# Graph attention layer with edge features, segment softmax and normalised output

A Trainium2 kernel in raw Bass, and a series of changes to it. Each change is traced through the code, then its result is given.

The kernel takes 200000 edges in 49 chunks of 16 groups of 256, with buffers such as `gat`, `elh`, `edge` and `bt` doubled by chunk parity. GpSimd gathers source rows into `gat`, the tensor engine turns edge attributes into `pt`, and the vector engine's `make_e` copies score columns into `elh` and adds rows and attributes into `edge`. The tensor engine gathers the attention scores in `sT_ps` through `bond_scores`, `near_scores` and `far_scores`; the vector engine finds each segment's maximum by forward and backward scans, and the scalar engine takes exponentials. The weights are multiplied into a one-hot window, the tensor engine sums `edge` through that window, the sums are added into `acc`, and blocks of nodes are then normalised and stored. Every hand-over between engines and DMAs is a counted semaphore written by hand.

## The inputs

The reference program's inputs, by name, type and shape:

~~~text
x: float32 [12500, 64]
src: int32 [200000]
dst: int32 [200000]
edge_attr_64: float32 [200000, 64]
L0_gnn_W: float32 [64, 128]
L0_gnn_attn_l: float32 [2, 64]
L0_gnn_attn_r: float32 [2, 64]
L0_gnn_bn_gamma: float32 [64]
L0_gnn_bn_beta: float32 [64]
~~~

## The kernel

This version passes the check below. Parts that the changes do not touch are left out, as marked.

~~~python
import concourse.bass as bass
from concourse import mybir
from contextlib import ExitStack
N, E, F, H = 12500, 200000, 64, 2
P = 128
EPP = 2
GROUP = P * EPP
WIN = 32
CG = 16
CT = CG * EPP
NQ = 4
GQ, TQ = CG // NQ, CT // NQ
RAW = 2
LEAD = 5
CHUNK = CG * GROUP
OC = P // CG
NCH = -(-E // CHUNK)
NGR = -(-E // GROUP)
NGP = NCH * CG
RP = 112
RG = NGP // RP
assert RP * RG == NGP
FULL = E // GROUP
TAIL = E - FULL * GROUP
assert FULL + 1 == NGR
FH = F + H
NB4 = 4
NOG = -(-NCH // OC)
OWC = H * OC * NB4
EPAD = NGP * GROUP
NACC = N + WIN
NP_, NB = 125, 100
assert NP_ * NB == N
PS = (0, 112, 125)
EW_ROWS = 12512
F1 = F + 1
BIG = 1.0e37
NEG_SLOPE, LN_EPS, BN_EPS = 0.2, 1e-5, 1e-5
BP = 96
GT = 125
SROW = H + H * (F + 1)
assert E % GT == 0 and N % GT == 0
NR = 2
ZBL = NP_ * NR
NZ = N // ZBL
assert NZ * ZBL == N
LAG = 2
BN6 = 6
PRE = NZ - 6
NH = N // EPP
ROW_BUFS = 4
ROW_FIRST = NCH - 1
BATCH = 16
BATCHES = (3, 2)
ROW_SPAN, ROW_SHARE = 8, 5
COL_G = 12
COL_FIRST = NCH
COL_BUFS = 4
COL_BATCH = 32
COL_BATCHES = (6, 1)
COL_ROUND = sum(COL_BATCHES)
def col_tiles(c):
    if c < COL_FIRST:
        return []
    return [(j, COL_G) for j in range(1 if c % 4 == 1 or c == NCH - 1 else EPP)]
def cols_upto(c):
    return sum(len(col_tiles(i)) for i in range(c + 1))
def col_batches_upto(c):
    n = cols_upto(c) * P // COL_BATCH
    return n - n // COL_ROUND, n // COL_ROUND
# ... lines 71 to 77 left out
ROW_CHUNKS = [c for c in range(NCH) if row_tiles(c)]
def rows_of_tile(c, j, g):
    return min(P, E - (c * CG + g) * GROUP - j * P)
def rows_due(n):
    return sum(rows_of_tile(c, *row_tiles(c)[0]) for c in ROW_CHUNKS[n % ROW_BUFS:n + 1:ROW_BUFS])
ZIN = NZ - 1
def z_upto(c):
    return max(0, min(c - LAG + 1 + 2 * (c == NCH - 1), ZIN))
def gnn_kernel(nc, x, src, dst, ea, w_l, gb_l, src_l, src_q, src_c, dst_l, dst_pad, dst_n, dst_r, base_l, base_q, base_o, ea_t, out):
    f32, i32, u8 = mybir.dt.float32, mybir.dt.int32, mybir.dt.uint8
    ALU, ACT, AX = mybir.AluOpType, mybir.ActivationFunctionType, mybir.AxisListType
    def view(ap, dims, off=0):
        return bass.AP(ap.tensor, ap.offset + off, [list(ap.ap[0])] + [list(d) for d in dims])
    with ExitStack() as ctx:
        def sb(name, shape, dt=f32):
            return ctx.enter_context(nc.sbuf_tensor(name, shape, dt))
        def sem(name):
            return ctx.enter_context(nc.semaphore(name))
        h_tab = nc.dram_tensor("h_tab", (N, FH), f32, kind="Internal").ap()
        er_tab = nc.dram_tensor("er_tab", ((EW_ROWS + WIN) * H,), f32, kind="Internal").ap()
        hT_tab = nc.dram_tensor("hT_tab", (F, N), f32, kind="Internal").ap()
        state_tab = nc.dram_tensor("state_tab", (N, SROW), f32, kind="Internal").ap()
        acc = sb("acc", [P, H, NACC])
        accf = acc[:, :, :].rearrange("p h n -> p (h n)")
        GS, ES, BS = CT * FH, CT * F1, CG // 2 * GROUP
        XR = GS + ES + BS
# ... lines 104 to 110 left out
        Z_IN = NZ - 5
        HALF = F // H
        CP = P - HALF
# ... lines 114 to 149 left out
        sdif = sb("sdif", [R2, GROUP])
        pT = sb("pT", [R2, GROUP])
        drow_i = sb("drow_i", [R2, GROUP + 2], i32)
        pen = sb("pen", [R2, GROUP + 1])
        pen_first = sb("pen_first", [R2, GROUP])
        pen_last = sb("pen_last", [R2, GROUP])
        lanes = sb("lanes", [P, max(3 * GROUP, NGP)])
        scans = lanes[0:R2, 0:2 * GROUP]
        fw, bw = scans[:, 0:GROUP], scans[:, GROUP:2 * GROUP]
        mx = lanes[0:R2, 2 * GROUP:3 * GROUP]
        bases = lanes[BP:BP + 1, 0:NGP].bitcast(i32)
        TAILC, HEADC, CONNF, LINKF, CONNB, LINKB = range(6)
        ends = sb("ends", [R2, 6, R2])
        rows = sb("rows", [R2, 6, R2])
        tail_in = sb("tail_in", [1, H, CG + 1])
        head_in = sb("head_in", [1, H, CG + 1])
        carry = sb("carry", [R2, 2, R2])
        cin, cout = (carry[0:1, i, :].rearrange("p (h g) -> p h g", h=H) for i in range(2))
        cc = sb("cc", [R2, 2, R2])
# ... lines 169 to 180 left out
        BOTH, MU, AVG, DEV, VAR, STD, SCALE, SHIFT = (slice(a, b) for a, b in ((0, 2), (2, 3), (3, 4), (4, 5), (5, 6), (6, 7),
# ... lines 182 to 184 left out
        GW = GROUP + 1
# ... lines 186 to 214 left out
        CLEAR = [(taken[0], H * NACC), (0, NB * F), (NB * F, 2 * NB * F), (2 * NB * F, taken[0])]
# ... lines 216 to 233 left out
        pt = [ctx.enter_context(nc.psum_tensor(f"pt{i}", [P, 512], f32)) for i in range(2)]
        p_s = ctx.enter_context(nc.psum_tensor("p_s", [P, 512], f32))
        p_m = ctx.enter_context(nc.psum_tensor("p_m", [P, 512], f32))
        p_r = ctx.enter_context(nc.psum_tensor("p_r", [P, 512], f32))
        p_q = ctx.enter_context(nc.psum_tensor("p_q", [P, 512], f32))
        po = [ctx.enter_context(nc.psum_tensor(f"po{i}", [P, 512], f32)) for i in range(2)]
# ... lines 240 to 252 left out
        QS = [(0, 24), (24, 48), (48, 72), (72, 100)]
        TURN = [(0, 2)] + [(b, b + 4) for b in range(2, NZ, 4)]
        assert TURN[-1][1] == NZ
        AFF = [(0, 2), (2, 6), (6, 10), (10, 18), (18, 26), (26, 38), (38, NZ)]
        OUT = [(0, 2), (2, 6), (6, 14), (14, 22), (22, 30), (30, 38), (38, 46), (46, NZ)]
# ... lines 258 to 263 left out
        drw_in = sem("drw_in")
        bases_in = sem("bases_in")
        bt_in = [sem(f"bt_in{i}") for i in range(2)]
        near_in = sem("near_in")
        drow_in = sem("drow_in")
        gat_in = [[sem(f"gat_in{q}_{k}") for k in range(NQ)] for q in range(2)]
        htab_in = sem("htab_in")
        ertab_in = sem("ertab_in")
        offs_in = sem("offs_in")
        offs_ok = sem("offs_ok")
        rows_in = [sem(f"rows_in{i}") for i in range(ROW_BUFS)]
        coffs_in = sem("coffs_in")
        coffs_ok = sem("coffs_ok")
# ... lines 277 to 368 left out
        r_kept = sem("r_kept")
        def base_regs(c, g0, g1, which=mybir.EngineType.DVE):
            return list(nc.values_load_multi_w_load_instructions(
                bases[0:1, c * CG + g0:c * CG + g1], engines=[which], min_val=0, max_val=N,
                skip_runtime_bounds_check_because="bases was clamped to [0, N] when it was made")[1])
        def groups_in(c):
            return min(CG, NGR - c * CG)
# ... lines 376 to 379 left out
        def sum_home(c, g):
            if c < NCH - 1:
                return po[g // 8], (g % 8) * H * WIN
            return (po[0], po[1], pt[1], p_s)[g // 4], (g % 4) * H * WIN
        SUMS = 2 * (NCH - 1) + len(sums_of(NCH - 1))
        def tiles_of(c, k):
            return [(j, g) for g in range(k * GQ, (k + 1) * GQ) for j in range(EPP)
                    if (c * CG + g) * GROUP + j * P < E
                    and (j, g) not in row_tiles(c) + col_tiles(c)]
# ... lines 389 to 393 left out
        assert len(col_batches) <= COL_ROUND * (NCH - COL_FIRST)
        def col_regs(c, o0, o1, which):
            return nc.values_load_multi_w_load_instructions(
                coffs[c:c + 1, o0:o1], engines=[which], min_val=0, max_val=N - 1,
                skip_runtime_bounds_check_because="src and dst hold numbers of nodes")[1]
        h_bytes = h_tab.rearrange("n f -> (n f)").bitcast(u8)
        def gathers_upto(c, k):
            return sum(len(tiles_of(i, k)) for i in range(c % 2, c + 1, 2))
        def if_flag(eng, which):
# ... lines 403 to 405 left out
        def z_bank(b):
            return {NZ - 4: po[0], NZ - 3: pt[0], NZ - 1: po[0]}.get(b, p_q)
        assert z_upto(NCH - 2) == NZ - 4
        def z_turned(b):
            return z_bank(b)[:, NR * H * F1:NR * H * F1 + NP_]
        def z_seen(c):
            return list(range(z_upto(c - 2), z_upto(c - 1)))
        HT = [(i, min(i + 4, NB // EPP)) for i in range(0, NB // EPP, 4)]
        HT_OF = [[n for n, (i, _) in enumerate(HT) if b0 <= i * EPP < b1] for b0, b1 in QS]
# ... lines 415 to 419 left out
        def ht_bank(n):
            return view(pt[n % 2][:, :], [[NP_, 4], [1, NP_]])
        ENG = mybir.EngineType
# ... lines 423 to 425 left out
        def _(sp):
            sp.dma_start(srcI[:, 0:RAW], src_l[:, 0:RAW]).then_inc(src0_in, 16)
            sp.dma_start(srcI[:, RAW:NCH], src_l[:, RAW:NCH]).then_inc(src_in, 16)
            sp.dma_start(drw_i[0:RP], bass.AP(dst_pad.tensor, 1, [[GROUP, RP], [RP * GROUP, RG], [1, GW]])).then_inc(drw_in, 16)
            def load_bond(c):
                if c >= 2:
                    sp.wait_ge(bond_turned, NQ * (c - 1))
                    sp.wait_ge(bond_scored, c - 1)
                sp.dma_start(bt[c % 2], ea_t[c]).then_inc(bt_in[c % 2], 16)
# ... lines 435 to 442 left out
            sp.dma_start(bases[:, :], base_l.rearrange("(p e) -> p e", p=1)).then_inc(bases_in, 16)
            sp.dma_start(base_b, bass.AP(base_l.tensor, 0, [[0, P], [1, NGP]])).then_inc(base_in, 16)
            for a in range(CG // NB4):
                sp.dma_start(base_4[a * WIN:(a + 1) * WIN].rearrange("p c b -> p (c b)"),
                             bass.AP(base_q.tensor, a * NCH * NB4, [[0, WIN], [1, NCH * NB4]])).then_inc(base_in, 16)
            sp.dma_start(rel_i[:, :], dst_l[:, :]).then_inc(dst_in, 16)
            load_dst(0)
# ... lines 450 to 453 left out
            for n, (i0, i1) in enumerate(HT):
                sp.wait_ge(hT_ok, n + 1)
                for b in range(EPP):
                    sp.dma_start(hT_tab[:, b * NH + i0 * NP_:b * NH + i1 * NP_].rearrange("f (i p) -> f i p", p=NP_),
                                 hT(n)[b * F:(b + 1) * F, 0:i1 - i0, :]).then_inc(hT_out[n % 4], 16)
            sp.wait_ge(er_ok, 1)
            for p0, p1 in zip(PS, PS[1:]):
                sp.dma_start(er_tab[0:N * H].rearrange("(p b) -> p b", b=NB * H)[p0:p1],
                             er[p0:p1].rearrange("p b h -> p (b h)")).then_inc(ertab_in, 16)
            sp.dma_start(er_tab[N * H:(EW_ROWS + WIN) * H].rearrange("(p e) -> p e", p=1), zrow[:, :]).then_inc(ertab_in, 16)
            sp.wait_ge(hrow_ok, len(QS))
            for p0, p1 in zip(PS, PS[1:]):
                sp.dma_start(h_tab.rearrange("(p b) f -> p b f", b=NB)[p0:p1], hrow[p0:p1]).then_inc(htab_in, 16)
            batches = [(n, r0) for n, c in enumerate(ROW_CHUNKS) for r0 in range(0, rows_of_tile(c, *row_tiles(c)[0]), BATCH)]
            assert len(batches) <= sum(BATCHES) * (NCH - ROW_FIRST + 1)
            def load_rows(c, part):
                b0 = sum(BATCHES) * (c - ROW_FIRST + 1) + part * BATCHES[0]
                for n, r0 in batches[b0:b0 + BATCHES[part]]:
                    if n >= ROW_BUFS:
                        sp.wait_ge(e_ok, NQ * (ROW_CHUNKS[n - ROW_BUFS] + 1))
                    for p, r in enumerate(far_regs(ROW_CHUNKS[n], r0, r0 + BATCH), r0):
                        sp.dma_start(row_tile[p:p + 1, n % ROW_BUFS, :].bitcast(u8),
# ... lines 476 to 480 left out
            for i in range(4):
                sp.wait_ge(hT_out[i], 32 * len(HT[i::4]))
            for i in range(H):
                sp.dma_start(hT_cols[:, i, :], hT_tab[i * HALF:(i + 1) * HALF, :]).then_inc(cols_table_in, 16)
            sp.wait_ge(offs_ok, 1)
            sp.wait_ge(htab_in, 32)
# ... lines 487 to 493 left out
                if c >= ROW_FIRST - 1:
                    sp.wait_ge(p_turned, c)
                    load_rows(c, 1)
            sp.wait_ge(zT_ok, Z_IN)
            sp.dma_start(zT[F:P, 0:Z_IN, :], view(acc[0:F, 1, :], [[NP_, Z_IN], [1, NP_]])).then_inc(z_packed, 16)
            sp.wait_ge(sums_made, 2 * (NCH - 1))
            sp.wait_ge(elh_ok, NQ * NCH)
            for p0, p1 in zip(PS, PS[1:]):
                sp.dma_start(xres[p0:p1], x.rearrange("(p b r) f -> p b (r f)", p=NP_, r=NR)[p0:p1]).then_inc(xres_in, 16)
            sp.wait_ge(sums_added, SUMS)
            with if_flag(sp, ENG.SP):
                sp.wait_ge(q_init, 1)
                sp.dma_start(state_tab.rearrange("(p b) c -> p b c", p=GT), view(g_init, [[0, N // GT], [1, SROW]])
                             ).then_inc(q_cleared, 16)
                with sp.Fori(0, E // GT) as i:
                    sp.wait_ge(q_free, i + 1)
                    for t, sm, a in ((g_src, q_src, src), (g_dst, q_dst, dst)):
                        sp.dma_start(t, a[bass.ds(i * GT, GT)].rearrange("(p o) -> p o", o=1)).then_inc(sm, 16)
                    row = dst[bass.ds(i * GT, GT)]
                    sp.dma_start(g_row_i, row.rearrange("(o e) -> o e", o=1).broadcast_to([GT, GT])).then_inc(q_row, 16)
                    sp.dma_start(g_ea, ea[bass.ds(i * GT, GT), :]).then_inc(q_ea, 16)
                sp.wait_ge(q_free, E // GT + 1)
                with sp.Fori(0, N // GT) as b:
                    sp.wait_ge(q_state_turned, b + 1)
                    sp.dma_start(g_old, state_tab[bass.ds(b * GT, GT), :]).then_inc(q_state_in, 16)
            for i, (b0, b1) in enumerate(OUT):
                sp.wait_ge(y_ok, 1 + [t1 for _, t1 in TURN].index(b1))
                sp.dma_start(y_rows[0:PS[1], b0:b1], xres[0:PS[1], b0:b1]).then_inc(out_in, 16)
            sp.wait_ge(htab_in, 32)
            sp.wait_ge(out_in, 32 * len(OUT))
        @block.gpsimd
        def _(pool):
# ... lines 526 to 536 left out
            def keep_step(c, at):
                if c >= LEAD:
                    keep_step_late(c, at)
                elif c == RAW + 2:
                    if at == 7:
                        pool.wait_ge(sums_made, 2 * (c - 2))
                    elif at == 16:
                        pool.wait_ge(p_turned, c - 1)
                    elif at == 27:
                        pool.wait_ge(p_turned, c)
                elif c == RAW + 1:
                    if at == 4:
                        pool.wait_ge(scores_made, c - 2)
                    elif at == 11:
                        pool.wait_ge(p_turned, c - 2)
                    elif at == 19:
                        pool.wait_ge(sums_made, 2 * (c - 2))
                    elif at == 27:
                        pool.wait_ge(p_turned, c - 1)
                elif c == RAW:
                    if at == 15:
                        pool.wait_ge(own_turned, 1)
                    elif at == 22:
                        pool.wait_ge(er_added, 1)
                    elif at == 28:
                        pool.wait_ge(e_ok, NQ * RAW)
                elif c == RAW - 1 and 3 <= at <= 24 and at % 3 == 0:
                    pool.wait_ge(hT_ok, len(HT) - (25 - at) // 2)
            def keep_step_late(c, at):
                last = c == NCH - 1
                if at == 1:
                    pool.wait_ge(sums_made, 2 * (c - 1))
                elif at == (13 if last else 17):
                    pool.wait_ge(p_turned, c - (c == LEAD or last))
                elif last and at == 22:
                    pool.wait_ge(sums_made, 2 * c)
            def gather(c, k):
                q = c % 2
                if c >= 2:
                    pool.wait_ge(e_ok, NQ * (c - 2) + k + 1)
                for n, (j, g) in enumerate(tiles_of(c, k), EPP * GQ * k):
                    keep_step(c, n)
                    row = gat[q][:, j, g, 0:F] if c < RAW else gat[q][:, j, g, :]
                    pool.indirect_dma_start(out=row, out_offset=None, in_=x if c < RAW else h_tab,
                                            in_offset=bass.IndirectOffsetOnAxis(ap=srcI[:, c, j, g:g + 1], axis=0)
                                            ).then_inc(gat_in[q][k], 16)
            pool.wait_ge(src0_in, 16)
            for k in range(NQ):
                gather(0, k)
# ... lines 586 to 602 left out
                def wait_for(producer, count):
                    pool.wait_ge(producer, count)
                    pool.sem_clear(producer)
# ... lines 606 to 625 left out
        def _(act):
# ... lines 627 to 640 left out
            def evacuate(n):
                act.wait_ge(hT_made, n + 1)
                if n >= 4:
                    act.wait_ge(er_rounds, n - 3)
                    act.wait_ge(hT_out[n % 4], 32 * (n // 4))
                w = HT[n][1] - HT[n][0]
                nc.scalar.activation(hT(n)[:, 0:w, :], ht_bank(n)[:, 0:w, :], ACT.Copy).then_inc(hT_ok, 1)
# ... lines 648 to 651 left out
            def raw_squares(c):
                act.wait_ge(raw_centred, c + 1)
                nc.scalar.activation(prod, gat[c][:, :, :, 0:F], ACT.Square).then_inc(raw_squared, 1)
            def raw_roots(c):
                act.wait_ge(raw_var, c + 1)
                nc.scalar.activation(g_var, g_var, ACT.Sqrt).then_inc(raw_root, 1)
# ... lines 658 to 674 left out
            raw_roots(0)
            act.wait_ge(er_rounds, len(HT))
            act.wait_ge(hrow_ok, len(QS))
            act.wait_ge(odd_ok, 1)
            for a, b in CLEAR[0:3]:
# ... lines 680 to 687 left out
            def z_keep(b, turned, kept):
                act.wait_ge(turned, b + 1)
                nc.scalar.activation(zT[:, b, :], z_turned(b), ACT.Copy).then_inc(kept, 1)
            def z_keep_halves(b):
# ... lines 692 to 694 left out
                kept.then_inc(zT_ok, 1)
            def load_cols(c):
                b0 = COL_ROUND * (c - COL_FIRST + 2)
                for cc, j, r0 in col_batches[b0:b0 + COL_BATCHES[0]]:
                    n = cols_upto(cc - 1) + j
                    if n >= COL_BUFS:
                        act.wait_ge(cols_read, n - COL_BUFS + 1)
                    for i, r in enumerate(col_regs(cc, j * P + r0, j * P + r0 + COL_BATCH, ENG.Activation), r0):
                        copied = nc.scalar.activation(view(cols[0:HALF, n % COL_BUFS, 0, i:i + 1], [[P, H]]),
                                                      view(acc[CP:P, 0, bass.ds(r, 1)], [[NACC, H]]), ACT.Copy)
                    copied.then_inc(cols_ok, 1)
            def chunk(c):
                if c == NCH - 1:
                    z_keep(NZ - 5, zT_made, zT_ok)
                if c == NCH - 1:
                    z_keep(NZ - 4, zT_made, zT_ok)
                act.wait_ge(open_diff, c + 1)
                if c:
                    act.wait_ge(open_all, c)
                nc.scalar.activation(fexp[:, :], fdif[:, :], ACT.Exp).then_inc(open_exp, 1)
                act.wait_ge(diff_ok, c + 1)
                if c:
                    act.wait_ge(p_turned, c)
                nc.scalar.activation(pT[:, :], sdif[:, :], ACT.Exp).then_inc(p_ok, 1)
                if c < NCH - 1:
                    for b in z_seen(c):
                        z_keep_halves(b)
                if COL_FIRST - 2 <= c < NCH - 2:
                    load_cols(c)
            def root_table():
                act.wait_ge(open_all, NCH)
                nc.scalar.activation(fexp[:, 0:1], ones[0:1, 0:1], ACT.Sqrt).then_inc(root_warm, 1)
# ... lines 727 to 733 left out
            act.wait_ge(coffs_ok, 1)
            act.wait_ge(cols_table_in, 32)
            for c in range(NCH - 1):
                chunk(c)
# ... lines 738 to 759 left out
        def _(pe):
            mm = nc.tensor.matmul
            def z_block(b, made, kept):
                before = [a for a in range(b) if z_bank(a) is z_bank(b)]
                if before:
                    pe.wait_ge(kept, before[-1] + 1)
                for r in range(NR):
                    for hd in range(H):
                        c0 = (r * H + hd) * F1
                        m = mm(z_bank(b)[0:NP_, c0:c0 + F1], view(acc[0:F1, hd, 0:1], [[NR, NP_]], b * ZBL + r),
                               wz[:, hd, :], start=True, stop=True)
                m.then_inc(made, 1)
# ... lines 772 to 800 left out
            def turn(c, k):
                n = NQ * c + k
                if k == 0:
                    pe.wait_ge(bt_in[c % 2], 16 * (c // 2 + 1))
                if n >= 2:
                    pe.wait_ge(e_ok, n - 1)
                if k == NQ - 1 and col_tiles(c):
                    pe.wait_ge(cols_ok, col_batches_upto(c)[0])
                    pe.wait_ge(cols_dve_ok, col_batches_upto(c)[1])
                for j in range(EPP):
                    for i in range(2):
                        at = (j * 2 + i) * P
                        m = nc.tensor.transpose(pt[n % 2][:, at:at + P], bt[c % 2][:, 2 * k + i, j * P:(j + 1) * P], ident[:, :])
                        if (j, GQ * k + 2 * i) in col_tiles(c):
                            for h in range(H):
                                m = mm(pt[n % 2][:, at + h * HALF:at + (h + 1) * HALF],
                                       cols[0:HALF, (cols_upto(c - 1) + j) % COL_BUFS, h, :], ident[0:HALF, 0:HALF],
                                       start=False, stop=True, skip_group_check=True)
                m.then_inc(bond_turned, 1)
            def bond_scores(c):
                if c:
                    pe.wait_ge(scores_ok, c)
                for i in range(CG // 2):
                    m = mm(sT_ps, wpair[:, i, :, :].rearrange("p h g -> p (h g)"), bt[c % 2][:, i, :],
                           start=(i == 0), stop=False, skip_group_check=True)
                m.then_inc(bond_scored, 1)
            def col_scores(c):
                for j, g in col_tiles(c):
                    for i in range(H):
                        m = mm(sT_ps[:, j * P:(j + 1) * P], col_w[0:HALF, i, :, :].rearrange("p h g -> p (h g)"),
                               cols[0:HALF, (cols_upto(c - 1) + j) % COL_BUFS, i, :], start=False, stop=False,
                               skip_group_check=True)
                    m.then_inc(cols_read, 1)
            def own_turn():
                pe.wait_ge(own_in, 16 * NOG)
# ... lines 836 to 843 left out
            def near_scores(c):
                pe.wait_ge(near_ok, c + 1)
                for b in range(NB4):
                    m = mm(sT_ps, er_st[:, b, :, :].rearrange("p h g -> p (h g)"), ohT[:, b, :], start=False, stop=False,
                           skip_group_check=True)
                m.then_inc(er_added, 1)
            def far_scores(c):
                pe.wait_ge(elh_ok, NQ * (c + 1))
                for j in range(EPP):
                    m = mm(sT_ps[:, j * P:(j + 1) * P], elh[:, c % 2, j, :, :].rearrange("p h g -> p (h g)"), ident[:, :],
                           start=False, stop=True, skip_group_check=True)
                m.then_inc(scores_made, 1)
            pe.wait_ge(hT_ok, len(HT))
            turn(0, 0)
            turn(0, 1)
# ... lines 859 to 870 left out
            def chunk(c):
                new_z = range(z_upto(c - 1), z_upto(c)) if c >= LAG else range(0)
                if c == NCH - 1:
                    pe.wait_ge(sums_added, 2 * c)
                    z_block(NZ - 4, z_made, zT_ok)
                    z_turn(NZ - 5, z_ok, zT_made)
                far_scores(c)
                for b in z_seen(c) if c < NCH - 1 else [NZ - 4]:
                    z_turn(b, z_ok, zT_made)
                if c == NCH - 1:
                    pe.wait_ge(e_ok, NQ * c + NQ - 1)
                    z_block(NZ - 3, z_made, zT_ok)
                    z_block(NZ - 2, z_made, zT_ok)
                if RAW <= c + 1 < NCH:
                    turn(c + 1, 0)
                    turn(c + 1, 1)
                pe.wait_ge(open_exp, c + 1)
                mm(fb_ps, ones[0:1, 0:F1], fexp[:, :], start=True, stop=True).then_inc(open_all, 1)
                pe.wait_ge(p_ok, c + 1)
                for j in range(EPP):
                    m = nc.tensor.transpose(p_e[:, :, j, :], pT[:, j * P:(j + 1) * P], ident[0:R2, 0:R2])
                m.then_inc(p_turned, 1)
                if RAW <= c + 1 < NCH:
                    turn(c + 1, 2)
                if c == NCH - 2:
                    for b in new_z:
                        pe.wait_ge(sums_added, 2 * c)
                        z_block(b, z_made, zT_ok)
                if c == NCH - 1:
                    z_turn(NZ - 3, z_ok, zT_made)
                    pe.wait_ge(zT_ok, NZ - 3)
                pe.wait_ge(e_ok, NQ * (c + 1))
                for i, (g0, g1) in enumerate(sums_of(c)):
                    if g0 == 0 or c == NCH - 1:
                        pe.wait_ge(scaled_ok, c + 1 + i)
                    if c and g0 % 8 == 0:
                        pe.wait_ge(sums_added, 2 * (c - 1) + g0 // 8 + 1)
                    for g in range(g0, g1):
                        bank, w0 = sum_home(c, g)
                        for j in range(EPP):
                            m = mm(bank[0:F1, w0:w0 + H * WIN], edge[c % 2][:, j, g, :],
                                   scaled[:, j * CG + g, :, :].rearrange("p h w -> p (h w)"),
                                   start=(j == 0), stop=(j == EPP - 1))
                    m.then_inc(sums_made, 1)
                if c + 1 < NCH:
                    bond_scores(c + 1)
                    near_scores(c + 1)
                if RAW <= c + 1 < NCH:
                    turn(c + 1, 3)
                    col_scores(c + 1)
                if c < NCH - 2:
                    for b in new_z:
                        pe.wait_ge(sums_added, 2 * c)
                        z_block(b, z_made, zT_ok)
# ... lines 925 to 959 left out
            for n, (b0, b1) in enumerate(TURN):
                pe.wait_ge(z_normed, 1 + [b0 < a1 for _, a1 in AFF].index(True))
                if n >= len(out_banks):
                    pe.wait_ge(y_ok, n - len(out_banks) + 1)
                for b in range(b0, b1):
                    m = nc.tensor.transpose(out_banks[n % len(out_banks)][0:NP_, (b - b0) * NR * F:(b - b0 + 1) * NR * F],
# ... lines 966 to 968 left out
        def _(dve):
            v = nc.vector
            done = [v_steps, 0]
            def step(ins):
                done[1] += 1
                ins.then_inc(done[0], 1)
                dve.wait_ge(done[0], done[1])
            def also(ins):
                done[1] += 1
                ins.then_inc(done[0], 1)
            def signal(s):
                dve.sem_inc(s, 1)
# ... lines 981 to 1005 left out
                    g = row_tiles(c)[0][1]
                    return [(gat[q][:, :, g0:g, :], slice(0, EPP), g0, g),
                            (row_tile[:, n:n + 1, :].unsqueeze(2), slice(0, 1), g, g + 1)]
                return [(gat[q][:, 0:1, g0:g1, :], slice(0, 1), g0, g1),
                        (gat[q][:, 1:2, g0:g1 - 1, :], slice(1, 2), g0, g1 - 1),
                        (row_tile[:, n:n + 1, :].unsqueeze(2), slice(1, 2), g1 - 1, g1)]
            def make_e(c, k):
                q = c % 2
                dve.wait_ge(gat_in[q][k], 16 * gathers_upto(c, k))
                if k == NQ - 1 and row_tiles(c):
                    n = ROW_CHUNKS.index(c)
                    dve.wait_ge(rows_in[n % ROW_BUFS], 16 * rows_due(n))
                for rows_h, js, g0, g1 in rows_of(c, k):
                    copied = v.tensor_copy(elh[:, q, js, :, g0:g1], rows_h[:, :, :, F:FH].rearrange("p j g h -> p j h g"))
                copied.then_inc(elh_ok, 1)
                dve.wait_ge(bond_turned, NQ * c + k + 1)
                turned = pt[k % 2][:, :].rearrange("p (j g f) -> p j g f", j=EPP, g=GQ)
                for rows_h, js, g0, g1 in rows_of(c, k):
                    added = v.tensor_tensor(edge[q][:, js, g0:g1, 0:F], rows_h[:, :, :, 0:F],
                                            turned[:, js, g0 - GQ * k:g1 - GQ * k, :], ALU.add)
                added.then_inc(e_ok, 1)
                fresh = [jg for jg in col_tiles(c + 2) if jg not in col_tiles(c)] if k == NQ - 1 and c + 2 < NCH else []
                if fresh:
                    dve.wait_ge(e_ok, NQ * (c + 1))
                    dve.wait_ge(elh_ok, NQ * (c + 1))
                    for j, g in fresh:
                        step(v.memset(gat[q][:, j, g, :], 0.0))
            per_row = [[CG, EPP], [1, CG], [0, F]]
            def centred(c):
                h = gat[c][:, :, :, 0:F]
                for k in range(NQ):
                    dve.wait_ge(gat_in[c][k], 16 * gathers_upto(c, k))
                step(v.tensor_reduce(g_mean, h, AX.X, ALU.add))
                step(v.tensor_scalar(far_m, g_mean, 1.0 / F, None, ALU.mult))
# ... lines 1040 to 1050 left out
            def scored(c):
                h = gat[c][:, :, :, 0:F]
                for hd in range(H):
                    step(v.tensor_tensor(prod, h, view(wb_ps[:, hd * F:(hd + 1) * F], [[0, EPP], [0, CG], [1, F]]),
                                         ALU.mult))
                    step(v.tensor_reduce(gat[c][:, :, :, F + hd], prod, AX.X, ALU.add))
# ... lines 1057 to 1123 left out
            normalised(0)
            dve.wait_ge(er_rounds, len(HT))
            step(v.tensor_copy(er[0:NP_], view(p_s[0:NP_, :], [[2 * H, NB], [1, H]], H)))
            step(v.tensor_copy(hrow[0:NP_, :, F:FH], view(p_s[0:NP_, :], [[2 * H, NB], [1, H]])))
# ... lines 1128 to 1133 left out
            def penalties(c):
                dve.wait_ge(drow_in, 16 * (c + 1))
                step(v.tensor_copy(drow, drow_i[:, :]))
                v.tensor_tensor(pen[:, :], drow_i[:, 1:GROUP + 2], drow[:, 0:GROUP + 1], ALU.not_equal).then_inc(drow_free, 1)
                own = drow[:, 1:GROUP + 1]
                also(v.tensor_scalar(pen_first[:, :], own, drow[:, 1:2], -BIG, ALU.not_equal, ALU.mult))
# ... lines 1140 to 1146 left out
                step(v.tensor_copy(view(ends[:, CONNF, :], [[(CONNB - CONNF) * R2, 2], [1, 1]]), view(pen[:, :], [[GROUP, 2], [1, 1]])))
            def make_onehot(c):
                step(v.tensor_tensor(onehot[:, :, :], view(iota, [[0, CT], [1, WIN]]),
                                     view(rel[:, c], [[1, CT], [0, WIN]]), ALU.is_equal))
            def make_near(c):
                dve.wait_ge(near_in, 16 * (c + 1))
                also(v.tensor_tensor(ohT, ohT_i[:, :, :], view(tgt[:, c * NB4:(c + 1) * NB4], [[1, NB4], [0, GROUP]]),
                                     ALU.is_equal))
                v.tensor_tensor(er_st[:, :, :, :], view(er_all[:, :], [[1, NB4], [OC * NB4, H], [0, CG]], c // OC * OWC + c % OC * NB4),
                                view(own[:, :, :], [[CG, NB4], [0, H], [1, CG]]), ALU.mult).then_inc(near_ok, 1)
# ... lines 1157 to 1175 left out
            dve.wait_ge(own_turned, 1)
            whole = NCH // OC
            step(v.tensor_copy(er_all[:, 0:whole * OWC], po[0][:, 0:whole * OWC]))
            step(v.tensor_copy(view(er_all[:, :], [[OC * NB4, H], [1, NCH % OC * NB4]], whole * OWC),
                               view(po[0][:, :], [[OC * NB4, H], [1, NCH % OC * NB4]], whole * OWC)))
            make_near(0)
            scored(1)
            for k in range(NQ):
                make_e(1, k)
            dve.wait_ge(ident_ok, 1)
            step(v.tensor_tensor(fold[:, 0, :].rearrange("p (r f) -> p r f", r=NR), view(ident[:, :], [[0, NR], [1, F]]),
                                 view(ident[:, :], [[0, NR], [1, F]], F), ALU.add))
            step(v.tensor_scalar(fold[:, 0, :], fold[:, 0, :], 1.0 / NR, None, ALU.mult))
# ... lines 1189 to 1202 left out
            def z_block(b, made, read, turned):
                z = z_bank(b)[0:NP_, :]
                n, zb = zw[0:NP_], zn[0:NP_, b % 2]
                dve.wait_ge(made, b + 1)
                step(v.tensor_scalar(rden[0:NP_], view(z, [[H * F1, NR], [F1, H]], F), 1e-30, float(H), ALU.max, ALU.mult))
                step(v.reciprocal(rden[0:NP_], rden[0:NP_]))
                step(v.tensor_tensor(n, view(z, [[H * F1, NR], [F1, H], [1, F]]),
                                     view(rden[0:NP_, 0, :], [[H, NR], [1, H], [0, F]]), ALU.mult))
                if b >= 2:
                    dve.wait_ge(turned, b - 1)
                v.tensor_tensor(zb, n[:, :, 0, :], n[:, :, 1, :], ALU.add).then_inc(read, 1)
# ... lines 1214 to 1217 left out
            def z_stat_halves(b):
                dve.wait_ge(zT_ok, b + 1)
                at = b * BN6 + (3 if b >= PRE else 0)
                for r in range(NR):
                    also(v.bn_stats(stats[r * F:(r + 1) * F, at:at + BN6], acc[0:F, r, b * NP_:(b + 1) * NP_]))
            def pre_stats():
                dve.wait_ge(done[0], done[1])
                step(v.bn_aggr(raw_stats[:, :], stats[:, 0:PRE * BN6]))
                also(v.tensor_copy(pre[:, 1:2], raw_stats[:, 0:1]))
                also(v.tensor_scalar(pre[:, 2:3], raw_stats[:, 1:2], float(PRE * NP_), None, ALU.mult))
            last_base = []
            def load_cols(c, i):
                if c == COL_FIRST - 2:
                    dve.wait_ge(cols_table_in, 32)
                b0 = COL_ROUND * (c - COL_FIRST + 2) + COL_BATCHES[0] + i
                for cc, j, r0 in col_batches[b0:b0 + 1]:
                    n = cols_upto(cc - 1) + j
                    if n >= COL_BUFS:
                        dve.wait_ge(cols_read, n - COL_BUFS + 1)
                    for i, r in enumerate(col_regs(cc, j * P + r0, j * P + r0 + COL_BATCH, ENG.DVE), r0):
                        copied = v.tensor_copy(view(cols[0:HALF, n % COL_BUFS, 0, i:i + 1], [[P, H]]),
                                               view(acc[CP:P, 0, bass.ds(r, 1)], [[NACC, H]]))
                    copied.then_inc(cols_dve_ok, 1)
            def chunk(c):
                last = c == NCH - 1
                if last:
                    base = last_base
                    z_block(NZ - 4, z_made, z_ok, zT_made)
                    make_e(c, NQ - 2)
                    make_e(c, NQ - 1)
                else:
                    if c >= RAW:
                        make_e(c, NQ - 1)
                    for b in z_seen(c):
                        z_block(b, z_made, z_ok, zT_made)
                    make_onehot(c)
                    base = base_regs(c, 0, 4)
                dve.wait_ge(scores_made, c + 1)
                step(v.tensor_scalar(s_low[:, :], sT_ps, NEG_SLOPE, None, ALU.mult))
                v.tensor_tensor(sL, sT_ps, s_low[:, :], ALU.max).then_inc(scores_ok, 1)
                dve.wait_ge(scores_ok, c + 1)
                also(v.tensor_tensor_scan(fw, pen[:, 0:GROUP], sL, -BIG, ALU.add, ALU.max))
                step(v.tensor_tensor_scan(view(bw, [[-1, GROUP]], GROUP - 1), view(pen[:, :], [[-1, GROUP]], GROUP),
                                          view(sL, [[-1, GROUP]], GROUP - 1), -BIG, ALU.add, ALU.max))
                step(v.tensor_copy(view(ends[:, TAILC, :], [[(HEADC - TAILC) * R2, 2], [1, 1]]),
                                   view(scans[:, :], [[1, 2], [1, 1]], GROUP - 1)))
                step(v.transpose(rows[:, :, :].rearrange("p i r -> p (i r)"), ends[:, :, :].rearrange("p i r -> p (i r)")))
                def rw(i, hd):
                    return rows[0:1, i, hd * CG:(hd + 1) * CG]
                for hd in range(H):
                    also(v.tensor_tensor_scan(tail_in[:, hd, 1:CG + 1], rw(LINKF, hd), rw(TAILC, hd),
                                              tail_in[:, hd, 0:1], ALU.add, ALU.max))
                    (step if hd else also)(v.tensor_tensor_scan(view(head_in[:, hd, :], [[-1, CG]], CG - 1),
                                              view(rw(LINKB, hd), [[-1, CG]], CG - 1),
                                              view(rw(HEADC, hd), [[-1, CG]], CG - 1), -BIG, ALU.add, ALU.max))
                also(v.tensor_tensor(cin, tail_in[:, :, 0:CG],
                                     rows[0:1, CONNF, :].rearrange("p (h g) -> p h g", h=H), ALU.add))
                step(v.tensor_tensor(cout, head_in[:, :, 1:CG + 1],
                                     rows[0:1, CONNB, :].rearrange("p (h g) -> p h g", h=H), ALU.add))
                step(v.tensor_tensor(fmax[:, :, :], cin[:, :, 0:1], head_in[:, :, 0:1], ALU.max))
                step(v.tensor_tensor(fdif[:, :], cin[:, :, 0], fmax[:, :, 0], ALU.subtract))
                signal(open_diff)
                also(v.transpose(cc[:, :, :].rearrange("p i r -> p (i r)"), carry[:, :, :].rearrange("p i r -> p (i r)")))
                step(v.tensor_tensor(mx_ps, fw, bw, ALU.max))
                step(v.scalar_tensor_tensor(mx_ps, pen_first[:, :], cc[:, 0, 0:1], mx_ps, ALU.add, ALU.max))
                step(v.scalar_tensor_tensor(mx[:, :], pen_last[:, :], cc[:, 1, 0:1], mx_ps, ALU.add, ALU.max))
                v.tensor_tensor(sdif[:, :], sL, mx[:, :], ALU.subtract).then_inc(diff_ok, 1)
                if last:
                    z_block(NZ - 3, z_made, z_ok, zT_made)
                else:
                    also(v.tensor_copy(tail_in[:, :, 0:1], tail_in[:, :, CG:CG + 1]))
# ... lines 1289 to 1296 left out
                if last:
                    for g0, g1 in sums_of(c):
                        for j in range(EPP):
                            t0, n = j * CG + g0, g1 - g0
                            part_ok = v.tensor_tensor(scaled[:, t0:t0 + n, :, :], view(onehot[:, t0:t0 + n, :], [[WIN, n], [0, H], [1, WIN]]),
                                                      view(p_m[:, t0:t0 + 1], [[1, n], [CT, H], [0, WIN]]), ALU.mult)
                        part_ok.then_inc(scaled_ok, 1)
                    z_stat(NZ - 4, zT_ok)
                    z_stat(NZ - 3, zT_ok)
                else:
                    v.tensor_tensor(scaled[:, :, :, :], view(onehot[:, :, :], [[WIN, CT], [0, H], [1, WIN]]),
                                    view(p_m[:, 0:H * CT], [[1, CT], [CT, H], [0, WIN]]), ALU.mult).then_inc(scaled_ok, 1)
                    base += base_regs(c, 8, CG)
                if c + 1 < NCH:
                    make_near(c + 1)
                if c == NCH - 2:
                    dve.wait_ge(scaled_ok, c + 1)
                    make_onehot(c + 1)
                    z_block(NZ - 5, z_made, z_ok, zT_made)
                for b in z_seen(c) if not last else []:
                    z_stat_halves(b)
                if RAW <= c + 1 < NCH - 1:
                    make_e(c + 1, 1)
                if c + 1 < NCH:
                    penalties(c + 1)
                if c == 0:
                    dve.wait_ge(acc_zeroed, len(CLEAR))
                dve.wait_ge(open_all, c + 1)
                at = acc[0:F1, :, bass.ds(base[0], 1)]
# ... lines 1326 to 1357 left out
            for i in range(2):
                dve.wait_ge(hT_out[i], 32 * len(HT[i::4]))
            for c in range(NCH - 2):
                chunk(c)
# ... lines 1362 to 1364 left out
                def run(_):
                    dve.drain()
# ... lines 1367 to 1449 left out
_INS = ["x", "src", "dst", "edge_attr_64"]
def kernel(**inputs):
# ... lines 1452 to 1486 left out
    for name, given in [(n, inputs[n]) for n in _INS] + list(lay.items()):
        a = _np.ascontiguousarray(given)
        arrays[f"in_{name}"] = a
        args.append(nc.dram_tensor(f"in_{name}", a.shape, _mybir.dt.from_np(a.dtype), kind="ExternalInput").ap())
    args.append(nc.dram_tensor("out_0", (N, F), _mybir.dt.float32, kind="ExternalOutput").ap())
# ... lines 1492 to 1495 left out
~~~

## The check

Each version is built for the chip and then run in the instruction-level simulator with its race detector on. The run must end, and the outputs must be finite and agree with the reference within bounds. A version can fail by a data race (a PSUM bank conflict among them), a semaphore race, a deadlock, NaN or inf, wrong values, a read of memory that it has not written, or a refusal by the build. The simulator fills memory that was never written with NaN and refuses most reads of bytes that still belong to an earlier tile.

## Change 1, to the kernel above

~~~diff
--- before.py
+++ after.py
@@ -45,6 +45,7 @@
 NZ = N // ZBL
 assert NZ * ZBL == N
 LAG = 2
+PACE = (12, 16, 20, 24)
 BN6 = 6
 PRE = NZ - 6
 NH = N // EPP
@@ -267,6 +268,7 @@
         near_in = sem("near_in")
         drow_in = sem("drow_in")
         gat_in = [[sem(f"gat_in{q}_{k}") for k in range(NQ)] for q in range(2)]
+        gathers_issued = sem("gathers_issued")
         htab_in = sem("htab_in")
         ertab_in = sem("ertab_in")
         offs_in = sem("offs_in")
@@ -576,6 +578,8 @@
                     pool.wait_ge(e_ok, NQ * (c - 2) + k + 1)
                 for n, (j, g) in enumerate(tiles_of(c, k), EPP * GQ * k):
                     keep_step(c, n)
+                    if n in PACE and LEAD <= c - 1 < NCH - 2:
+                        pool.sem_inc(gathers_issued, 1)
                     row = gat[q][:, j, g, 0:F] if c < RAW else gat[q][:, j, g, :]
                     pool.indirect_dma_start(out=row, out_offset=None, in_=x if c < RAW else h_tab,
                                             in_offset=bass.IndirectOffsetOnAxis(ap=srcI[:, c, j, g:g + 1], axis=0)
@@ -884,6 +888,7 @@
                 if RAW <= c + 1 < NCH:
                     turn(c + 1, 0)
                     turn(c + 1, 1)
+                    bond_scores(c + 1)
                 pe.wait_ge(open_exp, c + 1)
                 mm(fb_ps, ones[0:1, 0:F1], fexp[:, :], start=True, stop=True).then_inc(open_all, 1)
                 pe.wait_ge(p_ok, c + 1)
@@ -906,6 +911,8 @@
                     if c and g0 % 8 == 0:
                         pe.wait_ge(sums_added, 2 * (c - 1) + g0 // 8 + 1)
                     for g in range(g0, g1):
+                        if g % GQ == 0 and LEAD <= c < NCH - 2:
+                            pe.wait_ge(gathers_issued, len(PACE) * (c - LEAD) + g // GQ + 1)
                         bank, w0 = sum_home(c, g)
                         for j in range(EPP):
                             m = mm(bank[0:F1, w0:w0 + H * WIN], edge[c % 2][:, j, g, :],
@@ -913,7 +920,8 @@
                                    start=(j == 0), stop=(j == EPP - 1))
                     m.then_inc(sums_made, 1)
                 if c + 1 < NCH:
-                    bond_scores(c + 1)
+                    if c + 1 < RAW:
+                        bond_scores(c + 1)
                     near_scores(c + 1)
                 if RAW <= c + 1 < NCH:
                     turn(c + 1, 3)
~~~

The change adds a semaphore `gathers_issued` by which `pool` paces the sums in `pe`, and calls `bond_scores(c + 1)` earlier when `c + 1 >= RAW`. Two things are to be checked: whether every `gathers_issued` count that `pe` awaits is reached without `pool` needing those same sums, and whether DVE has finished with `sT_ps` when the earlier `bond_scores` overwrites it.

`LEAD` is 5, `NCH` is 49 and `GQ` is 4. `pe` awaits `gathers_issued` in chunks 5 to 46, at `4 * (c - 5) + g // GQ + 1`. `pool` increments it in the gathers of chunk `c + 1`, at `n` of 12, 16, 20 and 24: four per chunk, one queue, in that order. Ahead of those points `pool` waits on `e_ok` up to `4 * c`, on `sums_made` at `2 * c`, which the chunks before `c` supply, and at `n` of 17 on `p_turned` at `c + 1`. PE's `chunk(c)` makes that `p_turned` before its sums. No awaited count needs the sums of chunk `c`.

For `c + 1 >= RAW` the only call of `bond_scores(c + 1)` now follows `turn(c + 1, 1)`, and it first awaits `scores_ok` at `c + 1`. DVE raises that on `v.tensor_tensor(sL, sT_ps, s_low[:, :], ALU.max)`; the `s_low` product before it is a `step`, and the scans read `sL`. That increment needs `far_scores(c)`, which PE issued earlier. The `start=(i == 0)` matmul overwrites scores that have been read.

Verdict: it passes the check.

Result: the version passed the check.

## Change 2, to the kernel above

~~~diff
--- before.py
+++ after.py
@@ -153,13 +153,16 @@
         pen = sb("pen", [R2, GROUP + 1])
         pen_first = sb("pen_first", [R2, GROUP])
         pen_last = sb("pen_last", [R2, GROUP])
-        lanes = sb("lanes", [P, max(3 * GROUP, NGP)])
-        scans = lanes[0:R2, 0:2 * GROUP]
-        fw, bw = scans[:, 0:GROUP], scans[:, GROUP:2 * GROUP]
-        mx = lanes[0:R2, 2 * GROUP:3 * GROUP]
+        TAILC, CONNF, LINKF, CONNB, LINKB, HEADC = range(6)
+        ENDS0 = GROUP
+        HEAD0 = ENDS0 + HEADC * R2
+        MX0 = HEAD0 + GROUP
+        lanes = sb("lanes", [P, max(MX0 + GROUP, NGP)])
+        fw = lanes[0:R2, ENDS0 - GROUP + 1:ENDS0 + 1]
+        bw = lanes[0:R2, HEAD0:HEAD0 + GROUP]
+        mx = lanes[0:R2, MX0:MX0 + GROUP]
+        ends = lanes[0:R2, ENDS0:ENDS0 + 6 * R2].rearrange("p (i r) -> p i r", i=6)
         bases = lanes[BP:BP + 1, 0:NGP].bitcast(i32)
-        TAILC, HEADC, CONNF, LINKF, CONNB, LINKB = range(6)
-        ends = sb("ends", [R2, 6, R2])
         rows = sb("rows", [R2, 6, R2])
         tail_in = sb("tail_in", [1, H, CG + 1])
         head_in = sb("head_in", [1, H, CG + 1])
@@ -497,7 +500,7 @@
             sp.wait_ge(zT_ok, Z_IN)
             sp.dma_start(zT[F:P, 0:Z_IN, :], view(acc[0:F, 1, :], [[NP_, Z_IN], [1, NP_]])).then_inc(z_packed, 16)
             sp.wait_ge(sums_made, 2 * (NCH - 1))
-            sp.wait_ge(elh_ok, NQ * NCH)
+            sp.wait_ge(elh_ok, 2 * NCH)
             for p0, p1 in zip(PS, PS[1:]):
                 sp.dma_start(xres[p0:p1], x.rearrange("(p b r) f -> p b (r f)", p=NP_, r=NR)[p0:p1]).then_inc(xres_in, 16)
             sp.wait_ge(sums_added, SUMS)
@@ -574,6 +577,7 @@
                 q = c % 2
                 if c >= 2:
                     pool.wait_ge(e_ok, NQ * (c - 2) + k + 1)
+                    pool.wait_ge(elh_ok, 2 * (c - 2) + (2 if k == NQ - 1 else 1))
                 for n, (j, g) in enumerate(tiles_of(c, k), EPP * GQ * k):
                     keep_step(c, n)
                     row = gat[q][:, j, g, 0:F] if c < RAW else gat[q][:, j, g, :]
@@ -848,7 +852,7 @@
                            skip_group_check=True)
                 m.then_inc(er_added, 1)
             def far_scores(c):
-                pe.wait_ge(elh_ok, NQ * (c + 1))
+                pe.wait_ge(elh_ok, 2 * (c + 1))
                 for j in range(EPP):
                     m = mm(sT_ps[:, j * P:(j + 1) * P], elh[:, c % 2, j, :, :].rearrange("p h g -> p (h g)"), ident[:, :],
                            start=False, stop=True, skip_group_check=True)
@@ -884,6 +888,7 @@
                 if RAW <= c + 1 < NCH:
                     turn(c + 1, 0)
                     turn(c + 1, 1)
+                    bond_scores(c + 1)
                 pe.wait_ge(open_exp, c + 1)
                 mm(fb_ps, ones[0:1, 0:F1], fexp[:, :], start=True, stop=True).then_inc(open_all, 1)
                 pe.wait_ge(p_ok, c + 1)
@@ -913,7 +918,8 @@
                                    start=(j == 0), stop=(j == EPP - 1))
                     m.then_inc(sums_made, 1)
                 if c + 1 < NCH:
-                    bond_scores(c + 1)
+                    if c + 1 < RAW:
+                        bond_scores(c + 1)
                     near_scores(c + 1)
                 if RAW <= c + 1 < NCH:
                     turn(c + 1, 3)
@@ -1009,6 +1015,7 @@
                 return [(gat[q][:, 0:1, g0:g1, :], slice(0, 1), g0, g1),
                         (gat[q][:, 1:2, g0:g1 - 1, :], slice(1, 2), g0, g1 - 1),
                         (row_tile[:, n:n + 1, :].unsqueeze(2), slice(1, 2), g1 - 1, g1)]
+            g_joined = (NQ - 1) * GQ
             def make_e(c, k):
                 q = c % 2
                 dve.wait_ge(gat_in[q][k], 16 * gathers_upto(c, k))
@@ -1027,7 +1034,7 @@
                 fresh = [jg for jg in col_tiles(c + 2) if jg not in col_tiles(c)] if k == NQ - 1 and c + 2 < NCH else []
                 if fresh:
                     dve.wait_ge(e_ok, NQ * (c + 1))
-                    dve.wait_ge(elh_ok, NQ * (c + 1))
+                    dve.wait_ge(elh_ok, 2 * (c + 1))
                     for j, g in fresh:
                         step(v.memset(gat[q][:, j, g, :], 0.0))
             per_row = [[CG, EPP], [1, CG], [0, F]]
@@ -1256,11 +1263,9 @@
                 step(v.tensor_scalar(s_low[:, :], sT_ps, NEG_SLOPE, None, ALU.mult))
                 v.tensor_tensor(sL, sT_ps, s_low[:, :], ALU.max).then_inc(scores_ok, 1)
                 dve.wait_ge(scores_ok, c + 1)
-                also(v.tensor_tensor_scan(fw, pen[:, 0:GROUP], sL, -BIG, ALU.add, ALU.max))
+                step(v.tensor_tensor_scan(fw, pen[:, 0:GROUP], sL, -BIG, ALU.add, ALU.max))
                 step(v.tensor_tensor_scan(view(bw, [[-1, GROUP]], GROUP - 1), view(pen[:, :], [[-1, GROUP]], GROUP),
-                                          view(sL, [[-1, GROUP]], GROUP - 1), -BIG, ALU.add, ALU.max))
-                step(v.tensor_copy(view(ends[:, TAILC, :], [[(HEADC - TAILC) * R2, 2], [1, 1]]),
-                                   view(scans[:, :], [[1, 2], [1, 1]], GROUP - 1)))
+                                          view(fw, [[-1, GROUP]], GROUP - 1), -BIG, ALU.add, ALU.max))
                 step(v.transpose(rows[:, :, :].rearrange("p i r -> p (i r)"), ends[:, :, :].rearrange("p i r -> p (i r)")))
                 def rw(i, hd):
                     return rows[0:1, i, hd * CG:(hd + 1) * CG]
@@ -1274,12 +1279,11 @@
                                      rows[0:1, CONNF, :].rearrange("p (h g) -> p h g", h=H), ALU.add))
                 step(v.tensor_tensor(cout, head_in[:, :, 1:CG + 1],
                                      rows[0:1, CONNB, :].rearrange("p (h g) -> p h g", h=H), ALU.add))
+                also(v.transpose(cc[:, :, :].rearrange("p i r -> p (i r)"), carry[:, :, :].rearrange("p i r -> p (i r)")))
                 step(v.tensor_tensor(fmax[:, :, :], cin[:, :, 0:1], head_in[:, :, 0:1], ALU.max))
                 step(v.tensor_tensor(fdif[:, :], cin[:, :, 0], fmax[:, :, 0], ALU.subtract))
                 signal(open_diff)
-                also(v.transpose(cc[:, :, :].rearrange("p i r -> p (i r)"), carry[:, :, :].rearrange("p i r -> p (i r)")))
-                step(v.tensor_tensor(mx_ps, fw, bw, ALU.max))
-                step(v.scalar_tensor_tensor(mx_ps, pen_first[:, :], cc[:, 0, 0:1], mx_ps, ALU.add, ALU.max))
+                step(v.scalar_tensor_tensor(mx_ps, pen_first[:, :], cc[:, 0, 0:1], bw, ALU.add, ALU.max))
                 step(v.scalar_tensor_tensor(mx[:, :], pen_last[:, :], cc[:, 1, 0:1], mx_ps, ALU.add, ALU.max))
                 v.tensor_tensor(sdif[:, :], sL, mx[:, :], ALU.subtract).then_inc(diff_ok, 1)
                 if last:
~~~

The change lays `fw`, `ends` and `bw` over one another in `lanes`, scans `bw` from `fw`, moves `bond_scores` and the `cc` transpose earlier, and rewrites the `elh_ok` waits to two per chunk. Two things are to be checked: whether `ends` holds the right six columns when transposed into `rows`, and whether the `elh_ok` increments in `make_e` match the new wait counts.

With 32 columns to each entry of `ends`, `fw` ends at column 256 of `lanes`, column 0 of `TAILC`, and `bw` starts at 416, column 0 of `HEADC`. `CONNF` to `LINKB` lie in 288 to 415, which neither scan writes. Row 0 of `rows` is made of those column 0 values, so this place holds.

`make_e` keeps `copied.then_inc(elh_ok, 1)`, one per quarter and four per chunk. `far_scores(2)` now waits for 6, and chunks 0 and 1 alone give 8. Ahead of it on PE, `turn(2, 3)` awaits `e_ok` at 10, which covers `make_e(2, 1)` and not `make_e(2, 2)`. So `far_scores(2)` may read all 16 groups of `elh[:, 0, j, :, :]` while DVE's copy for quarter 2 writes groups 8 to 11. That copy precedes its own `bond_turned` wait, and DVE awaits chunk 2's `scores_made` only after `make_e(2, 3)`. Nothing orders the two: a data race on `elh`. `sp.wait_ge(elh_ok, 2 * NCH)` is short as well, 98 of 196, but is met much later.

Verdict: it fails with a data race.

Result: the version failed with a data race.

~~~text
RaceCondition: Single-core race (core 0)
WRITE(elh) without proper synchronization with prior op READ(elh) which is PE instruction #318, but this WRITE is only synchronized with PE instructions through #293.
Prior Instruction I-7104 :  PE Matmult wait:S[elh_ok]>=6 out=[dt.float32@p_s_set:[[512, 32], [1, 128]]] in=[dt.float32@ident_set:[[128, 128], [1, 128]], dt.float32@elh_set:[[128, 128], [1, 32]]] start_tensor_calc=False stop_tensor_calc=True tile_size=(128, 32) tile_position=(0, 0) 
Current Instruction I-12484 : DVE TensorCopy wait:S[gat_in0_2]>=256 out=[dt.float32@elh_set+8:[[128, 128], [16, 4], [1, 4]]] in=[dt.float32@work_set+592:[[12640, 128], [1056, 2], [1, 2], [66, 4]]]  update:S[elh_ok]++1
~~~

## Change 3, to the kernel above

~~~diff
--- before.py
+++ after.py
@@ -153,13 +153,16 @@
         pen = sb("pen", [R2, GROUP + 1])
         pen_first = sb("pen_first", [R2, GROUP])
         pen_last = sb("pen_last", [R2, GROUP])
-        lanes = sb("lanes", [P, max(3 * GROUP, NGP)])
-        scans = lanes[0:R2, 0:2 * GROUP]
-        fw, bw = scans[:, 0:GROUP], scans[:, GROUP:2 * GROUP]
-        mx = lanes[0:R2, 2 * GROUP:3 * GROUP]
+        TAILC, CONNF, LINKF, CONNB, LINKB, HEADC = range(6)
+        ENDS0 = GROUP
+        HEAD0 = ENDS0 + HEADC * R2
+        MX0 = HEAD0 + GROUP
+        lanes = sb("lanes", [P, max(MX0 + GROUP, NGP)])
+        fw = lanes[0:R2, ENDS0 - GROUP + 1:ENDS0 + 1]
+        bw = lanes[0:R2, HEAD0:HEAD0 + GROUP]
+        mx = lanes[0:R2, MX0:MX0 + GROUP]
+        ends = lanes[0:R2, ENDS0:ENDS0 + 6 * R2].rearrange("p (i r) -> p i r", i=6)
         bases = lanes[BP:BP + 1, 0:NGP].bitcast(i32)
-        TAILC, HEADC, CONNF, LINKF, CONNB, LINKB = range(6)
-        ends = sb("ends", [R2, 6, R2])
         rows = sb("rows", [R2, 6, R2])
         tail_in = sb("tail_in", [1, H, CG + 1])
         head_in = sb("head_in", [1, H, CG + 1])
@@ -884,6 +887,7 @@
                 if RAW <= c + 1 < NCH:
                     turn(c + 1, 0)
                     turn(c + 1, 1)
+                    bond_scores(c + 1)
                 pe.wait_ge(open_exp, c + 1)
                 mm(fb_ps, ones[0:1, 0:F1], fexp[:, :], start=True, stop=True).then_inc(open_all, 1)
                 pe.wait_ge(p_ok, c + 1)
@@ -913,7 +917,8 @@
                                    start=(j == 0), stop=(j == EPP - 1))
                     m.then_inc(sums_made, 1)
                 if c + 1 < NCH:
-                    bond_scores(c + 1)
+                    if c + 1 < RAW:
+                        bond_scores(c + 1)
                     near_scores(c + 1)
                 if RAW <= c + 1 < NCH:
                     turn(c + 1, 3)
@@ -1256,11 +1261,9 @@
                 step(v.tensor_scalar(s_low[:, :], sT_ps, NEG_SLOPE, None, ALU.mult))
                 v.tensor_tensor(sL, sT_ps, s_low[:, :], ALU.max).then_inc(scores_ok, 1)
                 dve.wait_ge(scores_ok, c + 1)
-                also(v.tensor_tensor_scan(fw, pen[:, 0:GROUP], sL, -BIG, ALU.add, ALU.max))
+                step(v.tensor_tensor_scan(fw, pen[:, 0:GROUP], sL, -BIG, ALU.add, ALU.max))
                 step(v.tensor_tensor_scan(view(bw, [[-1, GROUP]], GROUP - 1), view(pen[:, :], [[-1, GROUP]], GROUP),
-                                          view(sL, [[-1, GROUP]], GROUP - 1), -BIG, ALU.add, ALU.max))
-                step(v.tensor_copy(view(ends[:, TAILC, :], [[(HEADC - TAILC) * R2, 2], [1, 1]]),
-                                   view(scans[:, :], [[1, 2], [1, 1]], GROUP - 1)))
+                                          view(fw, [[-1, GROUP]], GROUP - 1), -BIG, ALU.add, ALU.max))
                 step(v.transpose(rows[:, :, :].rearrange("p i r -> p (i r)"), ends[:, :, :].rearrange("p i r -> p (i r)")))
                 def rw(i, hd):
                     return rows[0:1, i, hd * CG:(hd + 1) * CG]
@@ -1277,9 +1280,7 @@
                 step(v.tensor_tensor(fmax[:, :, :], cin[:, :, 0:1], head_in[:, :, 0:1], ALU.max))
                 step(v.tensor_tensor(fdif[:, :], cin[:, :, 0], fmax[:, :, 0], ALU.subtract))
                 signal(open_diff)
-                also(v.transpose(cc[:, :, :].rearrange("p i r -> p (i r)"), carry[:, :, :].rearrange("p i r -> p (i r)")))
-                step(v.tensor_tensor(mx_ps, fw, bw, ALU.max))
-                step(v.scalar_tensor_tensor(mx_ps, pen_first[:, :], cc[:, 0, 0:1], mx_ps, ALU.add, ALU.max))
+                step(v.scalar_tensor_tensor(mx_ps, pen_first[:, :], cc[:, 0, 0:1], bw, ALU.add, ALU.max))
                 step(v.scalar_tensor_tensor(mx[:, :], pen_last[:, :], cc[:, 1, 0:1], mx_ps, ALU.add, ALU.max))
                 v.tensor_tensor(sdif[:, :], sL, mx[:, :], ALU.subtract).then_inc(diff_ok, 1)
                 if last:
~~~

The change overlays `fw`, `ends` and `bw` in `lanes`, scans `bw` from `fw`, calls `bond_scores` earlier, and takes out the separate maximum, the copy into `ends` and the transpose after `signal(open_diff)`. Two things are to be checked: whether `cc` holds the current chunk's `carry` when `mx_ps` and `mx` are computed, and whether `ends` keeps its `CONNF` to `LINKB` values across both scans.

`cin` and `cout` are views of row 0 of `carry`. The transpose of `carry` into `cc` stood after `signal(open_diff)`; the diff deletes it and adds none. The printed lines run unbroken from the `cout` add through `fmax`, `fdif` and `signal(open_diff)` to `v.scalar_tensor_tensor(mx_ps, pen_first[:, :], cc[:, 0, 0:1], bw, ALU.add, ALU.max)`, and the next line takes `cc[:, 1, 0:1]`. Nothing between moves `carry` into `cc`, and `cc = sb("cc", [R2, 2, R2])` only reserves the bytes. In `chunk(0)` the scalar operand is therefore memory that was never written, and the simulator refuses the read. On a chip the carried maxima of segments that cross groups would come from stale bytes.

`fw` ends at column 256 of `lanes` and `bw` starts at 416. `CONNF` to `LINKB` occupy 288 to 415 between them, so both scans leave those columns alone, and the boundary values land in column 0 of `TAILC` and of `HEADC`. This place holds; the run stops at `cc`.

Verdict: it reads memory that it has not written, or goes out of bounds.

Result: the version read memory that it had not written, or went out of bounds.

~~~text
RuntimeError: Attempt to read data for sbuf tensor cc (id: 53) accessed memory that's uninitialized
~~~

## Change 4, to the kernel above

~~~diff
--- before.py
+++ after.py
@@ -153,13 +153,16 @@
         pen = sb("pen", [R2, GROUP + 1])
         pen_first = sb("pen_first", [R2, GROUP])
         pen_last = sb("pen_last", [R2, GROUP])
-        lanes = sb("lanes", [P, max(3 * GROUP, NGP)])
-        scans = lanes[0:R2, 0:2 * GROUP]
-        fw, bw = scans[:, 0:GROUP], scans[:, GROUP:2 * GROUP]
-        mx = lanes[0:R2, 2 * GROUP:3 * GROUP]
+        TAILC, CONNF, LINKF, CONNB, LINKB, HEADC = range(6)
+        ENDS0 = GROUP
+        HEAD0 = ENDS0 + HEADC * R2
+        MX0 = HEAD0 + GROUP
+        lanes = sb("lanes", [P, max(MX0 + GROUP, NGP)])
+        fw = lanes[0:R2, ENDS0 - GROUP + 1:ENDS0 + 1]
+        bw = lanes[0:R2, HEAD0:HEAD0 + GROUP]
+        mx = lanes[0:R2, MX0:MX0 + GROUP]
+        ends = lanes[0:R2, ENDS0:ENDS0 + 6 * R2].rearrange("p (i r) -> p i r", i=6)
         bases = lanes[BP:BP + 1, 0:NGP].bitcast(i32)
-        TAILC, HEADC, CONNF, LINKF, CONNB, LINKB = range(6)
-        ends = sb("ends", [R2, 6, R2])
         rows = sb("rows", [R2, 6, R2])
         tail_in = sb("tail_in", [1, H, CG + 1])
         head_in = sb("head_in", [1, H, CG + 1])
@@ -574,6 +577,7 @@
                 q = c % 2
                 if c >= 2:
                     pool.wait_ge(e_ok, NQ * (c - 2) + k + 1)
+                    pool.wait_ge(scores_made, c - 1)
                 for n, (j, g) in enumerate(tiles_of(c, k), EPP * GQ * k):
                     keep_step(c, n)
                     row = gat[q][:, j, g, 0:F] if c < RAW else gat[q][:, j, g, :]
@@ -884,6 +888,7 @@
                 if RAW <= c + 1 < NCH:
                     turn(c + 1, 0)
                     turn(c + 1, 1)
+                    bond_scores(c + 1)
                 pe.wait_ge(open_exp, c + 1)
                 mm(fb_ps, ones[0:1, 0:F1], fexp[:, :], start=True, stop=True).then_inc(open_all, 1)
                 pe.wait_ge(p_ok, c + 1)
@@ -913,7 +918,8 @@
                                    start=(j == 0), stop=(j == EPP - 1))
                     m.then_inc(sums_made, 1)
                 if c + 1 < NCH:
-                    bond_scores(c + 1)
+                    if c + 1 < RAW:
+                        bond_scores(c + 1)
                     near_scores(c + 1)
                 if RAW <= c + 1 < NCH:
                     turn(c + 1, 3)
@@ -1256,11 +1262,9 @@
                 step(v.tensor_scalar(s_low[:, :], sT_ps, NEG_SLOPE, None, ALU.mult))
                 v.tensor_tensor(sL, sT_ps, s_low[:, :], ALU.max).then_inc(scores_ok, 1)
                 dve.wait_ge(scores_ok, c + 1)
-                also(v.tensor_tensor_scan(fw, pen[:, 0:GROUP], sL, -BIG, ALU.add, ALU.max))
+                step(v.tensor_tensor_scan(fw, pen[:, 0:GROUP], sL, -BIG, ALU.add, ALU.max))
                 step(v.tensor_tensor_scan(view(bw, [[-1, GROUP]], GROUP - 1), view(pen[:, :], [[-1, GROUP]], GROUP),
-                                          view(sL, [[-1, GROUP]], GROUP - 1), -BIG, ALU.add, ALU.max))
-                step(v.tensor_copy(view(ends[:, TAILC, :], [[(HEADC - TAILC) * R2, 2], [1, 1]]),
-                                   view(scans[:, :], [[1, 2], [1, 1]], GROUP - 1)))
+                                          view(fw, [[-1, GROUP]], GROUP - 1), -BIG, ALU.add, ALU.max))
                 step(v.transpose(rows[:, :, :].rearrange("p i r -> p (i r)"), ends[:, :, :].rearrange("p i r -> p (i r)")))
                 def rw(i, hd):
                     return rows[0:1, i, hd * CG:(hd + 1) * CG]
@@ -1274,12 +1278,11 @@
                                      rows[0:1, CONNF, :].rearrange("p (h g) -> p h g", h=H), ALU.add))
                 step(v.tensor_tensor(cout, head_in[:, :, 1:CG + 1],
                                      rows[0:1, CONNB, :].rearrange("p (h g) -> p h g", h=H), ALU.add))
+                also(v.transpose(cc[:, :, :].rearrange("p i r -> p (i r)"), carry[:, :, :].rearrange("p i r -> p (i r)")))
                 step(v.tensor_tensor(fmax[:, :, :], cin[:, :, 0:1], head_in[:, :, 0:1], ALU.max))
                 step(v.tensor_tensor(fdif[:, :], cin[:, :, 0], fmax[:, :, 0], ALU.subtract))
                 signal(open_diff)
-                also(v.transpose(cc[:, :, :].rearrange("p i r -> p (i r)"), carry[:, :, :].rearrange("p i r -> p (i r)")))
-                step(v.tensor_tensor(mx_ps, fw, bw, ALU.max))
-                step(v.scalar_tensor_tensor(mx_ps, pen_first[:, :], cc[:, 0, 0:1], mx_ps, ALU.add, ALU.max))
+                step(v.scalar_tensor_tensor(mx_ps, pen_first[:, :], cc[:, 0, 0:1], bw, ALU.add, ALU.max))
                 step(v.scalar_tensor_tensor(mx[:, :], pen_last[:, :], cc[:, 1, 0:1], mx_ps, ALU.add, ALU.max))
                 v.tensor_tensor(sdif[:, :], sL, mx[:, :], ALU.subtract).then_inc(diff_ok, 1)
                 if last:
~~~

The change overlays `fw`, `ends` and `bw` in `lanes`, scans `bw` from `fw`, moves `bond_scores` and the `cc` transpose earlier, and adds a `scores_made` wait to `gather`. Two things are to be checked: whether the scans leave the right boundary values in `ends` without disturbing its other columns, and whether `far_scores` can always reach the count `gather` awaits without that gather's data.

`fw` covers columns 1 to 256 of `lanes` and `bw` 416 to 671. `ends` covers 256 to 447, so the last `fw` value is column 0 of `TAILC`, the first `bw` value is column 0 of `HEADC`, and `CONNF` to `LINKB`, 288 to 415, are untouched. Only row 0 of `rows` is used, which is made of those column 0 values. The `fw` scan is now a `step`, so the `bw` scan reads finished values, and a backward maximum over forward maxima is the whole segment's maximum. The `cc` transpose is counted by `also` before the `fmax` `step`, whose wait covers it.

`gather(c, k)` awaits `scores_made` at `c - 1`, and `far_scores` adds one per chunk, so `far_scores(c - 2)` is the last needed. It awaits `elh_ok` at `4 * (c - 1)`, filled by `make_e(c - 2, 3)` from gathers that `pool` issued two chunks earlier. The turns ahead of it on PE await `e_ok` up to `4 * (c - 2) + 2`, or for `c` of 2, where chunk 1's turns may also come first, at most 6, which chunks 0 and 1 supply. Nothing there uses a row of chunk `c`, so no circle closes.

Verdict: it passes the check.

Result: the version passed the check.

## Change 5, on top of change 4

~~~diff
--- before.py
+++ after.py
@@ -577,7 +577,6 @@
                 q = c % 2
                 if c >= 2:
                     pool.wait_ge(e_ok, NQ * (c - 2) + k + 1)
-                    pool.wait_ge(scores_made, c - 1)
                 for n, (j, g) in enumerate(tiles_of(c, k), EPP * GQ * k):
                     keep_step(c, n)
                     row = gat[q][:, j, g, 0:F] if c < RAW else gat[q][:, j, g, :]
~~~

The change removes the `scores_made` wait from `gather`, which leaves the `e_ok` wait ahead of each quarter's gathers. Two things are to be checked: whether `e_ok` alone shows that every read of the `gat` quarter by `make_e`, the copy into `elh` included, is over before it is overwritten, and whether `make_e` still rewrites `elh` only after `far_scores` has read it.

`make_e` copies columns `F:FH` of a quarter into `elh`, then adds columns `0:F` into `edge`; both run on DVE, and the add's last piece raises `e_ok`. `gather(c, k)` awaits `4 * (c - 2) + k + 1`, which is the add of `make_e(c - 2, k)` in the same `gat` half. The Trainium skill's page "TensorE: Matmul & The Clock Gate" gives VectorE's queue as strict FIFO, so the copy goes through the engine's one pipeline ahead of the add. The copy's reads are therefore over when the add completes, and `e_ok` covers both.

`make_e(c, k)` writes `elh[:, c % 2]`, last read by `far_scores(c - 2)`. Every DVE `chunk` runs `dve.wait_ge(scores_made, c + 1)`, so `chunk(c - 2)` ends with that read finished. The printed calls come later in DVE order: `make_e(c + 1, 1)` sits after this wait in its chunk, and the `NQ - 1` quarter opens the chunk after it. The version it starts from also held this order by the gather's wait; DVE's own wait gives it alone.

Verdict: it passes the check.

Result: the version passed the check.
